# A change to a kernel

A Trainium2 kernel in raw Bass. Each change is traced through the code before it is run; then its result is given, and at the end why.

## The inputs

From the reference program:

~~~python
kernel_name = 'mk_hybrid_d2_jaxref_r8_d1c876'
~~~

The reference program's inputs, by name, type and shape:

~~~text
L0_attn_a_hidden_states: float32 [4, 512, 256]
L0_attn_a_W_in_x: float32 [512, 256]
L0_attn_a_W_in_z: float32 [512, 256]
L0_attn_a_conv_w: float32 [512, 1, 4]
L0_attn_a_conv_b: float32 [512]
L0_attn_a_W_param: float32 [1152, 512]
L0_attn_a_W_dt: float32 [32, 128]
L0_attn_a_b_dt: float32 [32]
L0_attn_a_A_log: float32 [32, 16]
L0_attn_a_D: float32 [512]
L0_attn_a_W_out: float32 [256, 512]
L0_attn_b_ln_q_g: float32 [256]
L0_attn_b_ln_q_b: float32 [256]
L0_attn_b_Wq: float32 [256, 256]
L0_attn_b_bq: float32 [256]
L0_attn_b_ln_kv_g: float32 [256]
L0_attn_b_ln_kv_b: float32 [256]
L0_attn_b_Wkv: float32 [256, 512]
L0_attn_b_bkv: float32 [512]
L0_attn_b_ln_h_g: float32 [16]
L0_attn_b_ln_h_b: float32 [16]
L0_attn_b_Wo: float32 [256, 256]
L0_attn_b_bo: float32 [256]
L0_ffn_router_w: float32 [256, 8]
L0_ffn_w_gate: float32 [8, 256, 128]
L0_ffn_w_up: float32 [8, 256, 128]
L0_ffn_w_down: float32 [8, 128, 256]
L0_ffn_sw_gate: float32 [256, 256]
L0_ffn_sw_up: float32 [256, 256]
L0_ffn_sw_down: float32 [256, 256]
L1_attn_a_q_a_w: float32 [192, 256]
L1_attn_a_q_a_ln_w: float32 [192]
L1_attn_a_q_b_w: float32 [3072, 192]
L1_attn_a_kv_a_w: float32 [1088, 256]
L1_attn_a_kv_a_ln_w: float32 [64]
L1_attn_a_kv_b_w: float32 [4096, 64]
L1_attn_a_o_w: float32 [256, 2048]
L1_attn_a_sp_q_w: float32 [256, 256]
L1_attn_a_sp_k_w: float32 [256, 256]
L1_attn_a_sp_v_w: float32 [256, 256]
L1_attn_a_sp_o_w: float32 [256, 256]
L1_attn_a_gate_w: float32 [2, 256]
L1_attn_a_gate_b: float32 [2]
L1_attn_b_Wq: float32 [256, 256]
L1_attn_b_Wk: float32 [64, 256]
L1_attn_b_Wv: float32 [64, 256]
L1_attn_b_memory: float32 [64, 64]
L1_attn_b_memory_norm: float32 [64, 1]
L1_attn_b_memory_weight: float32 [1]
L1_ffn_gate_w: float32 [16, 256]
L1_ffn_expert_gate_up: float32 [16, 352, 256]
L1_ffn_expert_down: float32 [16, 256, 176]
L1_ffn_shared_gate_up: float32 [1408, 256]
L1_ffn_shared_down: float32 [256, 704]
L1_ffn_shared_gate_vec: float32 [1, 256]
~~~

## The kernel

This version passes the check below. Parts that the changes do not touch are left out, as marked.

~~~python
from contextlib import ExitStack
import numpy as np
import concourse.bass as bass
from concourse import mybir
F32 = mybir.dt.float32
F32R = mybir.dt.float32r
U32 = mybir.dt.uint32
ALU = mybir.AluOpType
ACT = mybir.ActivationFunctionType
AX = mybir.AxisListType
P = 128
D = 256
KD = D // P
NB, L = 4, 512
T = NB * L
QT = L // P
# ... lines 17 to 20 left out
E_ = (8, 16)
TOP = (2, 4)
I_ = (128, 176)
S_ = (256, 704)
NT = tuple((e * i + s + P - 1) // P for e, i, s in zip(E_, I_, S_))
GT = (5, 7)
# ... lines 27 to 33 left out
class Count:
    def __init__(self, sem, table, name):
        self.sem, self.table, self.name = sem, table, name
# ... lines 37 to 44 left out
    def step(self, what=None):
        self.n += 1
        if what is not None:
            self.table[(self.name, what)] = (self.n, self.loop)
        return 1
    def mark(self, what):
        self.table[(self.name, what)] = (self.n, self.loop)
    def per(self, loop):
        return self.table.get((self.name, "per", loop), 1)
    def at(self, what, b=0):
        n, loop = self.table.get((self.name, what), (START + 1, None))
        return n if loop is None else b * self.per(loop) + n
    def begun(self, loop, b):
        return b * self.per(loop) + self.table.get((self.name, "begin", loop), START)
# ... lines 59 to 62 left out
        self.at, self.n = {}, 0
# ... lines 64 to 79 left out
C_FFN = [Layout(("router", KD, E_[j] + j), ("iota", 1, QT * E_[j]), ("ident", 1, P)) for j in (0, 1)]
# ... lines 81 to 98 left out
def build(nc, io, out, plan, table):
    ctx = ExitStack()
    with ctx:
        def sb(name, shape, dt=F32):
            return ctx.enter_context(nc.sbuf_tensor(name, shape, dt))
        def sem(name):
            return ctx.enter_context(nc.semaphore(name))
        x = sb("x", [P, KD, T])
# ... lines 107 to 115 left out
        bank = [ps[i // 2][:, i % 2, :] for i in range(8)]
        PE = Count(sem("tensor_done"), table, "PE")
        V = Count(sem("vector_done"), table, "V")
        A = Count(sem("scalar_done"), table, "A")
        G = Count(sem("gpsimd_done"), table, "G")
        raw_in = [sem(f"raw_in{i}") for i in range(NRAW)]
# ... lines 122 to 127 stand in the diff
        def stage_start(eng, s):
            if s:
                for other in (PE, V, A, G):
                    eng.wait_ge(other.sem, other.at(("end", s - 1)))
        def constants_in(eng, s):
# ... lines 133 to 136 left out
        def later(count, *whats):
            return max(whats, key=lambda what: table.get((count.name, what), (0, None))[0])
# ... lines 139 to 146 left out
        def cut_pieces(pool, dests, first):
            for i, (nh, hi, nl, lo, before) in enumerate(dests):
                p = first + i
                for other, count in before:
                    pool.wait_ge(other.sem, count)
# ... lines 152 to 154 left out
                if nl:
                    nc.gpsimd.tensor_tensor(lo, raw[:, p % NRAW, :nl], hi[:, 0:nl].bitcast(F32),
                                            ALU.subtract).then_inc(G.sem, G.step(("cut", p)))
# ... lines 158 to 163 left out
        def inverse(dve, b, dst, src, turned, agree=32, add=None):
            n = 32 // agree
            nc.vector.transpose(turned, src).then_inc(V.sem, V.step())
            dve.wait_ge(V.sem, V.last(b))
            of = turned.rearrange("p (c n r) -> p n c r", n=n, r=agree)[:, :, :, 0]
# ... lines 169 to 175 left out
            back = to.rearrange("p n (c r) -> p c n r", r=1).to_broadcast([P, L // 32, n, agree])
# ... lines 177 to 181 left out
            def alloc(name, shape, dt=F32):
                return space.enter_context(nc.sbuf_tensor(f"{name}_{tag}", shape, dt))
            return space, alloc
        def weights(tag, lay, alloc, lo=True):
# ... lines 186 to 201 left out
        def spread(dve, dst, of, agree=32):
            n = 32 // agree
            dve.wait_ge(V.sem, V.last())
            back = of.rearrange("p (n c r) -> p c n r", n=n, r=1).to_broadcast([P, L // 32, n, agree])
            return nc.vector.transpose(dst.rearrange("p (c n r) -> p c n r", n=n, r=agree), back)
        def columns_of(turned, agree=32):
# ... lines 208 to 222 left out
        def front_vec(dve, s, ev, psum, xc, sq, dev, roots):
            kind, b = ev[:2]
            if kind == "mean":
                dve.wait_ge(PE.sem, PE.at((s, ev)))
                for k in range(KD):
                    nc.vector.tensor_tensor(xc[:, k, :], x[:, k, b * L:(b + 1) * L], psum,
                                            ALU.subtract).then_inc(V.sem, V.step((s, ev)))
# ... lines 230 to 232 left out
            elif kind == "xn":
                dve.wait_ge(A.sem, A.at((s, ("dev", b))))
                nc.vector.reciprocal(few[:, 0, :], roots[:, 0, :]).then_inc(V.sem, V.step())
                spread(dve, dev, few[:, 0, :]).then_inc(V.sem, V.step())
                dve.wait_ge(V.sem, V.last())
                for k in range(KD):
                    nc.vector.tensor_tensor(xc[:, k, :], xc[:, k, :], dev, ALU.mult).then_inc(V.sem, V.step((s, ev)))
        def cut(pool, s, ev, hi, lo, of, before):
            for other, count in before:
                pool.wait_ge(other.sem, count)
            nc.gpsimd.tensor_copy(hi, of).then_inc(G.sem, G.step())
            pool.wait_ge(G.sem, G.last())
            nc.gpsimd.tensor_tensor(lo, of, hi.bitcast(F32), ALU.subtract).then_inc(G.sem, G.step((s, ev)))
        def mamba():
            C, W, H = C_MAMBA, W_MAMBA, H_MAMBA
            space, alloc = stage_memory()
            c = alloc("c", [P, C.n])
            WH, WL, p1, d1 = weights("w_mamba", W, alloc)
# ... lines 251 to 315 left out
            def pool(pool, s):
# ... lines 317 to 320 left out
                for ev in events:
# ... lines 322 to 329 left out
                    elif kind == "u cut":
                        m = ev[2]
                        pool.wait_ge(A.sem, A.at((s, "u hi", b, m)))
                        nc.gpsimd.tensor_tensor(UL[:, m, :], u[:, b % 2, m, :], UH[:, m, :].bitcast(F32),
                                                ALU.subtract).then_inc(G.sem, G.step((s, ev)))
                    elif kind == "y cut":
                        m = ev[2]
                        pool.wait_ge(A.sem, A.at((s, "y hi", b, m)))
                        nc.gpsimd.tensor_tensor(YL[:, m, :], y[:, m % 2, :], YH[:, m, :].bitcast(F32),
                                                ALU.subtract).then_inc(G.sem, G.step((s, ev)))
            def pe(pe, s):
# ... lines 341 to 347 left out
                for ev in events:
                    kind, b = ev[:2]
                    if kind in readers and aux_no[ev] >= len(AUX):
                        old = order[aux_no[ev] - len(AUX)]
                        count, mark = readers[old[0]]
                        count_at = count.at((s, (mark,) + old[1:])) if mark else count.at((s, old))
                        pe.wait_ge(count.sem, count_at)
# ... lines 355 to 407 left out
            def act(act, s):
                constants_in(act, s)
                nc.scalar.activation(negA[:, :], c[:, C.whole("A_log")], ACT.Exp).then_inc(A.sem, A.step((s, "exp A")))
                for ev in events:
# ... lines 412 to 414 left out
                    elif kind == "wx":
# ... lines 416 to 419 left out
                        nc.scalar.activation(pad[:, m, MK - 1:], psum(ev), ACT.Copy).then_inc(A.sem, A.step((s, ev)))
# ... lines 421 to 424 left out
                    elif kind == "u cut":
# ... lines 426 to 429 left out
                        nc.scalar.activation(UH[:, m, :], u[:, b % 2, m, :], ACT.Copy).then_inc(A.sem, A.step((s, "u hi", b, m)))
# ... lines 431 to 454 left out
                    elif kind == "y cut":
# ... lines 456 to 459 left out
                        nc.scalar.activation(YH[:, m, :], y[:, m % 2, :], ACT.Copy).then_inc(A.sem, A.step((s, "y hi", b, m)))
            def vec(dve, s):
                constants_in(dve, s)
                def after_last():
                    dve.wait_ge(V.sem, V.last())
# ... lines 465 to 468 left out
                nc.vector.tensor_scalar(negA[:, :], negA[:, :], -1.0, None, ALU.mult).then_inc(V.sem, V.step())
# ... lines 470 to 473 left out
                nc.vector.tensor_tensor(WDL[:, :, :], rate, WDH[:, :, :].bitcast(F32), ALU.subtract).then_inc(V.sem, V.step((s, "rate lo")))
                for ev in events:
# ... lines 476 to 482 left out
                    elif kind == "conv":
# ... lines 484 to 488 left out
                        nc.vector.tensor_scalar(to, pad[:, m, 0:L], c[:, C.of("conv_w", 0, m * MK, m * MK + 1)],
                                                c[:, C.of("conv_b", 0, m, m + 1)], ALU.mult, ALU.add).then_inc(V.sem, V.step())
                        for k in range(1, MK):
                            after_last()
                            nc.vector.scalar_tensor_tensor(to, pad[:, m, k:k + L], c[:, C.of("conv_w", 0, m * MK + k, m * MK + k + 1)],
                                                           to, ALU.mult, ALU.add).then_inc(V.sem, V.step((s, ev)))
                    elif kind == "one":
# ... lines 496 to 498 left out
                        nc.vector.scalar_tensor_tensor(sp_[:, 4, :], sp_[:, 3, :], -1.0, sp_[:, 1, :], ALU.add,
                                                       ALU.subtract).then_inc(V.sem, V.step())
                    elif kind == "delta":
                        dve.wait_ge(A.sem, A.at((s, "log", b)))
                        after_last()
                        nc.vector.tensor_tensor(sp_[:, 3, :], sp_[:, 0, :], sp_[:, 4, :], ALU.subtract).then_inc(V.sem, V.step())
# ... lines 505 to 509 left out
                        nc.vector.tensor_tensor(SLO[0:MH, :], sp_[:, 3, :], SHI[0:MH, :].bitcast(F32),
                                                ALU.subtract).then_inc(V.sem, V.step((s, ev)))
                    elif kind == "scan":
                        m = ev[2]
                        of, to = u[:, b % 2, m, :], y[:, m % 2, :]
                        dve.wait_ge(PE.sem, PE.at((s, ("step", b, m))))
                        dve.wait_ge(A.sem, A.at((s, "a bar", b, m)))
                        nc.vector.tensor_tensor(du, of, psum(("step", b, m)), ALU.mult).then_inc(V.sem, V.step((s, ("du", b, m))))
                        dve.wait_ge(PE.sem, PE.at((s, ("B", b, m))))
                        after_last()
                        nc.vector.tensor_tensor(bu, du, param(("B", b, m)), ALU.mult).then_inc(V.sem, V.step((s, ("bu", b, m))))
                        after_last()
                        nc.vector.tensor_tensor_scan(hs, ab[:, m % 2, :], bu, 0.0, ALU.mult, ALU.add).then_inc(V.sem, V.step((s, ev)))
                        dve.wait_ge(PE.sem, PE.at((s, ("C", b, m))))
                        after_last()
                        nc.vector.tensor_tensor(y1, hs, param(("C", b, m)), ALU.mult).then_inc(V.sem, V.step((s, ("y1", b, m))))
                        after_last()
                        nc.vector.scalar_tensor_tensor(y1, of, c[:, C.of("Dp", 0, m, m + 1)], y1, ALU.mult,
# ... lines 528 to 533 left out
                        nc.vector.tensor_tensor(to, y1, zs[:, m, :], ALU.mult).then_inc(V.sem, V.step((s, ("gated", b, m))))
# ... lines 535 to 540 left out
        def ffn(j):
            E, top, nt, gt = E_[j], TOP[j], NT[j], GT[j]
            NE = E + j
            NR = nt if j else E * I_[j] // P
            NG = nt // gt
# ... lines 546 to 550 left out
            XH = alloc("xn_hi", [P, KD, T], F32R)
            XL = alloc("xn_lo", [P, KD, T], F32R)
            CT = alloc("combine", [P, T], F32R)
            WH = alloc("w_hi", [P, 2, gt, TW + P], F32R)
            WL = alloc("w_lo", [P, 2, gt, TW], F32R)
            HH = alloc("h_hi", [P, 3, L], F32R)
            HL = alloc("h_lo", [P, 3, L], F32R)
            lg = alloc("logits", [P, QT, NE])[:, :, :]
            pr = alloc("probs", [P, QT, E])[:, :, :]
            mask = alloc("mask", [P, QT, E])[:, :, :]
            eq = alloc("eq", [P, QT, E])[:, :, :]
            cw = alloc("cw", [P, QT, P])[:, :, :]
            cwr = alloc("cw_whole", [P, QT, NE])[:, :, :]
            st = alloc("gate_exp", [P, QT])[:, :]
            top8 = alloc("top8", [P, QT, 8])[:, :, :]
# ... lines 566 to 571 stand in the diff
            space.close()
            iota = c[:, C.whole("iota")].rearrange("p (q e) -> p q e", q=QT)
            seq = [(g, ch, t) for g in range(NG) for ch in range(NB) for t in range(gt)]
            N = len(seq)
            WEIGHTS, ROUTE = bank[4], bank[5]
            chain = (("mean", "squared"), ("var", "dev"), ("xn", "xn cut"), ("logits", "exp", "shares"), ("chosen",), ("combine",),
                     ("turned",))
            before = [[] for _ in range(N + 2)]
            begin = [(kind, 0) for kinds in chain[:3] for kind in kinds] + [("logits", 0), ("exp", 0)]
            begin += [("mean", 1), ("squared", 1), ("up", 0), ("silu", 0), ("up", 1), ("silu", 1), ("shares", 0), ("chosen", 0), ("combine", 0), ("turned", 0)]
            for b in range(1, NB):
                for step, kinds in enumerate(chain):
                    i = b * gt - len(chain) + step
# ... lines 585 to 592 left out
            for i in range(N + 2):
                if 1 < i < N:
                    events += [("up", i), ("silu", i)]
                if 0 < i <= N:
                    events += [("hi", i - 1), ("lo", i - 1)]
                if i < N:
                    events += [("weights", i), ("h", i)]
                events += before[i]
                if i >= 2:
                    events.append(("down", i - 2))
                    if seq[i - 2][2] == gt - 1:
                        events.append(("added", i - 2))
            route = [ev for ev in events if ev[0] in ("mean", "var", "logits", "turned")]
            route_no = {ev: n for n, ev in enumerate(route)}
            def wp(i, k, part):
                g, _, t = seq[i]
                o = KD * 2 * P + k * P if part == "down" else (k * 2 + (part == "up")) * P
# ... lines 610 to 615 stand in the diff
                stage_start(sp, s)
                sp.dma_start(c[:, :], io[f"c_ffn{j}"]).then_inc(c_in, 16)
                send_pieces(sp, pieces, first[s], ahead(s))
            def pool(pool, s):
                stage_start(pool, s)
                def piece(t):
                    g, i = divmod(t, gt)
                    before = [(PE, PE.at((s, ("down", (g - 1) * NB * gt - 1))))] if g >= 2 else []
                    cut_pieces(pool, [(TW + P, WH[:, g % 2, i, :], TW, WL[:, g % 2, i, :], before)], first[s] + t)
                due = {}
                for t in range(gt, nt):
                    g, i = divmod(t, gt)
                    due[(g - 1) * NB * gt + 3 + 3 * i] = t
                piece(0)
                for ev in events:
                    kind, b = ev
                    if kind == "xn cut":
                        cut(pool, s, ev, XH[:, :, b * L:(b + 1) * L], XL[:, :, b * L:(b + 1) * L], xc[:, :, :],
                            [(V, V.at((s, ("xn", b))))])
                        if b == 0:
                            for t in range(1, gt):
                                piece(t)
                    elif kind == "lo":
                        pool.wait_ge(A.sem, A.at((s, ("hi", b))))
                        nc.gpsimd.tensor_tensor(HL[:, b % 3, :], hb[:, b % 2, :], HH[:, b % 3, :].bitcast(F32),
                                                ALU.subtract).then_inc(G.sem, G.step((s, ev)))
                        if b in due:
                            piece(due[b])
            def pe(pe, s):
                for ev in events:
# ... lines 646 to 651 stand in the diff
                        front_pe(pe, s, ev, ROUTE, sq).then_inc(PE.sem, PE.step((s, ev)))
                    elif kind == "logits":
                        if b == 0:
                            constants_in(pe, s)
                        pe.wait_ge(V.sem, V.at((s, ("xn", b))))
                        for q in range(QT):
                            for k in range(KD):
                                last = nc.tensor.matmul(ROUTE[:, q * NE:(q + 1) * NE], xc[:, k, q * P:(q + 1) * P],
                                                        c[:, C.of("router", k)], start=k == 0, stop=k == KD - 1)
                        last.then_inc(PE.sem, PE.step((s, ev)))
                    elif kind == "turned":
                        pe.wait_ge(V.sem, V.at((s, ("combine", b))))
                        for q in range(QT):
                            last = nc.tensor.transpose(ROUTE[:, q * P:(q + 1) * P], cw[:, q, :], c[:, C.whole("ident")])
                        last.then_inc(PE.sem, PE.step((s, ev)))
                    elif kind == "up":
                        i = b
                        g, ch, t = seq[i]
                        if ch == 0:
                            pe.wait_ge(G.sem, G.at(("cut", first[s] + g * gt + t)))
                        if g == 0 and t == 0:
                            pe.wait_ge(G.sem, G.at((s, ("xn cut", ch))))
                        if i >= 2:
                            pe.wait_ge(V.sem, V.at((s, "gated", i - 2)))
                        for part, bk in (("gate", i % 2), ("up", 2 + i % 2)):
                            for k in range(KD):
                                wh, wl = wp(i, k, part)
                                last = mm3(bank[bk], wh, wl, XH[:, k, ch * L:(ch + 1) * L],
                                           XL[:, k, ch * L:(ch + 1) * L], k == 0, k == KD - 1)
                            last.then_inc(PE.sem, PE.step((s, part, i)))
# ... lines 682 to 689 stand in the diff
                            nc.tensor.matmul(WEIGHTS, WH[:, g % 2, t, TW:TW + P], CT[:, ch * L:(ch + 1) * L],
                                             start=True, stop=True).then_inc(PE.sem, PE.step((s, "weights", i)))
                    elif kind == "down":
                        i = b
                        g, ch, t = seq[i]
                        pe.wait_ge(G.sem, G.at((s, ("lo", i))))
                        if t == 0 and i >= gt:
                            pe.wait_ge(V.sem, V.at((s, ("added", i - 1))))
                        for m in range(KD):
                            wh, wl = wp(i, m, "down")
                            last = mm3(bank[6 + m], wh, wl, HH[:, i % 3, :], HL[:, i % 3, :], t == 0, t == gt - 1)
                        last.then_inc(PE.sem, PE.step((s, ev)))
            def act(act, s):
                for ev in events:
# ... lines 704 to 709 stand in the diff
                        if j:
                            nc.scalar.activation(st, lg[:, :, E], ACT.Exp, scale=-1.0).then_inc(A.sem, A.step((s, ev)))
                    elif kind == "silu":
                        i = b
                        act.wait_ge(PE.sem, PE.at((s, "gate", i)))
                        if i >= 2:
                            act.wait_ge(V.sem, V.at((s, "gated", i - 2)))
                        nc.scalar.activation(sg[:, i % 2, :], bank[i % 2], ACT.Silu).then_inc(A.sem, A.step((s, ev)))
                    elif kind == "hi":
                        i = b
                        act.wait_ge(V.sem, V.at((s, ("h", i))))
# ... lines 721 to 726 stand in the diff
                for ev in events:
                    kind, b = ev
                    if ev == ("logits", 0):
                        constants_in(dve, s)
                        nc.vector.memset(cw, 0.0).then_inc(V.sem, V.step())
                    if kind in ("mean", "var", "xn"):
# ... lines 733 to 735 left out
                        front_vec(dve, s, ev, ROUTE, xc, sq, dev, roots)
                    elif kind == "logits":
                        dve.wait_ge(PE.sem, PE.at((s, ev)))
                        lgp = ROUTE[:, 0:QT * NE].rearrange("p (q e) -> p q e", q=QT)
# ... lines 740 to 743 left out
                        nc.vector.tensor_tensor(lg[:, :, 0:E], lgp[:, :, 0:E], idf[:, :, 0:1].to_broadcast([P, QT, E]),
                                                ALU.subtract).then_inc(V.sem, V.step((s, ev)))
                    elif kind == "shares":
# ... lines 747 to 751 left out
                        nc.vector.tensor_tensor(pr, pr, idf[:, :, 2:3].to_broadcast([P, QT, E]), ALU.mult).then_inc(V.sem, V.step((s, ev)))
                    elif kind == "chosen":
# ... lines 754 to 763 left out
                        for k in range(top):
                            after_last()
                            nc.vector.tensor_tensor(eq if k else mask, iota, idf[:, :, k:k + 1].to_broadcast([P, QT, E]),
# ... lines 767 to 770 left out
                    elif kind == "combine":
                        after_last()
                        nc.vector.tensor_tensor(mask, mask, pr, ALU.mult).then_inc(V.sem, V.step())
# ... lines 774 to 778 left out
                        nc.vector.tensor_tensor(cwr[:, :, 0:E], mask, idf[:, :, 2:3].to_broadcast([P, QT, E]),
                                                ALU.mult).then_inc(V.sem, V.step())
                        if j:
                            nc.vector.tensor_scalar(idf[:, :, 3], st, 1.0, None, ALU.add).then_inc(V.sem, V.step())
                            after_last()
                            nc.vector.reciprocal(cwr[:, :, E], idf[:, :, 3]).then_inc(V.sem, V.step())
                        after_last()
# ... lines 786 to 792 stand in the diff
                    elif kind == "h":
                        i = b
                        dve.wait_ge(A.sem, A.at((s, ("silu", i))))
                        dve.wait_ge(PE.sem, PE.at((s, "up", i)))
                        if i >= 2:
                            dve.wait_ge(G.sem, G.at((s, ("lo", i - 2))))
# ... lines 799 to 808 stand in the diff
                        dve.wait_ge(PE.sem, PE.at((s, ("down", b))))
                        nc.vector.tensor_tensor(x[:, :, ch * L:(ch + 1) * L], x[:, :, ch * L:(ch + 1) * L],
                                                ps[3][:, :, :], ALU.add).then_inc(V.sem, V.step((s, ev)))
            return {"sync": sync, "pool": pool, "pe": pe, "act": act, "vec": vec, "pieces": nt}
        AUXB = (3, 4, 5, 7)
        SCORES = (0, 1, 2)
        class Heads:
# ... lines 816 to 859 left out
            def schedule(self, begin, end, reader):
                for g in range(self.NG):
                    n = g + 1
                    if n < self.NG:
                        mx, had = self.maxima(n), 0
                        for pos, count in ((0, 1), (1, 3), (3, 3), (4, 2), (6, 2), (7, 2), (9, 3)):
                            self.slots[g][pos] = mx[had:had + count] + self.slots[g][pos]
                            had += count
# ... lines 868 to 962 left out
            def act(self, act, s, ev):
# ... lines 964 to 973 left out
                elif kind == "eq":
                    g, t = ev[1:]
                    act.wait_ge(PE.sem, PE.at((s, ev)))
                    nc.scalar.activation(self.QS[:, g % 2, t, :], self.psum(ev), ACT.Copy).then_inc(A.sem, A.step((s, ev)))
                elif kind == "v":
# ... lines 979 to 983 left out
                    nc.scalar.activation(self.VA[:, b % 2, q, :, 0:self.width], of, ACT.Copy).then_inc(A.sem, A.step((s, ev)))
# ... lines 985 to 989 left out
                elif kind == "sums":
                    g = ev[1]
                    act.wait_ge(PE.sem, PE.at((s, ("pv", g, QT - 1))))
                    if g >= 2:
                        act.wait_ge(V.sem, V.at((s, "turned", g - 2)))
                    nc.scalar.activation(self.OS[:, g % 2, :], bank[6], ACT.Copy).then_inc(A.sem, A.step((s, ev)))
# ... lines 996 to 1003 left out
            def vec(self, dve, s, ev, turned):
# ... lines 1005 to 1016 left out
                elif kind == "norm":
# ... lines 1018 to 1020 left out
                    nc.vector.transpose(turned, self.OS[:, g % 2, :]).then_inc(V.sem, V.step((s, "turned", g)))
# ... lines 1022 to 1025 left out
                    nc.vector.tensor_tensor(blocks[:, :, 0:width], blocks[:, :, 0:width],
                                            few[:, 0, :].rearrange("p (c r) -> p c r", r=1).to_broadcast([P, L // 32, width]),
                                            ALU.mult).then_inc(V.sem, V.step())
# ... lines 1029 to 1031 left out
                    nc.vector.transpose(self.REC[:, g % 2, :], turned).then_inc(V.sem, V.step((s, ev)))
# ... lines 1033 to 1040 left out
        def rotary():
            C, W, H = C_ROT, W_ROT, H_ROT
            space, alloc = stage_memory()
            c = alloc("c", [P, C.n])
            WH, WL, p1, d1 = weights("w_rotary", W, alloc)
# ... lines 1046 to 1059 left out
            turned, cm, sm, t0, t1, sqh, norm = (flat[:, i * L:(i + 1) * L] for i in range(7))
# ... lines 1061 to 1105 left out
            def pe(pe, s):
                heads.s, heads.last_piece, ready = s, first[s] + npieces - 1, False
                for ev in events:
# ... lines 1109 to 1114 left out
                    if kind not in ("mean", "var") and not ready:
                        constants_in(pe, s)
                        pe.wait_ge(G.sem, G.at(("cut", first[s] + len(p1) - 1)))
# ... lines 1118 to 1165 left out
            def act(act, s):
                for ev in events:
# ... lines 1168 to 1188 left out
                    elif kind == "rot":
# ... lines 1190 to 1194 left out
                        nc.scalar.activation(rc[:, i // 2, :], psum(ev), ACT.Copy).then_inc(A.sem, A.step((s, ev)))
# ... lines 1196 to 1208 left out
            def pool(pool, s):
                pool_loads(pool, s)
                for ev in events:
# ... lines 1212 to 1218 left out
                    elif kind == "head scaled":
                        i = ev[2]
                        pool.wait_ge(V.sem, V.at((s, ("head spread", b, i))))
                        nc.gpsimd.tensor_tensor(rc[:, i // 2, :], rc[:, i // 2, :], z[:, i // 2, :], ALU.mult).then_inc(G.sem, G.step((s, ev)))
# ... lines 1223 to 1225 left out
            def vec(dve, s):
                def after_last():
                    dve.wait_ge(V.sem, V.last())
                def begin():
# ... lines 1230 to 1237 left out
                    nc.vector.tensor_tensor(BVR[32:33, :], c[32:33, C.whole("bv")], BVR[32:33, :].bitcast(F32),
                                            ALU.subtract).then_inc(V.sem, V.step((s, "bias rows")))
                for ev in events:
# ... lines 1241 to 1247 left out
                    elif kind == "power":
# ... lines 1249 to 1251 left out
                        nc.vector.tensor_tensor(some[:, 1, :], columns_of(sq[:, 0, :])[:, 0, :], some[:, 0, :], ALU.mult).then_inc(V.sem, V.step())
                        after_last()
                        nc.vector.tensor_tensor(some[:, 1, :], some[:, 1, :], some[:, 0, :], ALU.mult).then_inc(V.sem, V.step((s, ev)))
                    elif kind == "xn":
# ... lines 1256 to 1261 left out
                        nc.vector.tensor_tensor(some[:, 2, :], some[:, 2, :], some[:, 0, :], ALU.mult).then_inc(V.sem, V.step())
                        spread(dve, dev, some[:, 2, :]).then_inc(V.sem, V.step())
                        spread(dve, norm, roots[:, 1, :]).then_inc(V.sem, V.step())
                        after_last()
                        for k in range(KD):
                            nc.vector.tensor_tensor(xc[:, k, :], xc[:, k, :], dev, ALU.mult).then_inc(V.sem, V.step((s, ev)))
                        for m_, t_ in ((cm, "cos"), (sm, "sin")):
                            nc.vector.scalar_tensor_tensor(m_, norm, SD ** -0.25, c[:, C.whole(t_)], ALU.mult,
                                                           ALU.mult).then_inc(V.sem, V.step((s, "turning", b)))
                        if b == 0:
                            begin()
                    elif kind == "qk":
# ... lines 1274 to 1280 left out
                        nc.vector.scalar_tensor_tensor(t0, psum(ev), bias, cm, ALU.add, ALU.mult).then_inc(V.sem, V.step())
                        nc.vector.scalar_tensor_tensor(t1, psum(ev), bias, sm, ALU.add, ALU.mult).then_inc(V.sem, V.step((s, ev)))
# ... lines 1283 to 1288 left out
                    elif kind == "head spread":
# ... lines 1290 to 1292 left out
                        spread(dve, z[:, i // 2, :], few[:, :, :].rearrange("p n c -> p (n c)"), SD).then_inc(V.sem, V.step((s, ev)))
# ... lines 1294 to 1302 left out
        def pattern():
            C, W, H = C_PAT, W_PAT, H_PAT
            space, alloc = stage_memory()
            c = alloc("c", [P, C.n])
            WH, WL, p1, d1 = weights("w_pattern", W, alloc)
# ... lines 1308 to 1314 left out
            turned = alloc("o_turned", [P, L])[:, :]
# ... lines 1316 to 1358 left out
            def pe(pe, s):
                heads.s, heads.last_piece, ready = s, first[s] + npieces - 1, False
                for ev in events:
# ... lines 1362 to 1367 left out
                    if kind not in ("mean", "var") and not ready:
                        constants_in(pe, s)
                        pe.wait_ge(G.sem, G.at(("cut", first[s] + len(p1) - 1)))
# ... lines 1371 to 1409 left out
            def act(act, s):
                for ev in events:
# ... lines 1412 to 1418 left out
                    elif kind == "qk":
# ... lines 1420 to 1422 left out
                        nc.scalar.activation(CH[:, ev[2], :], psum(ev), ACT.Copy).then_inc(A.sem, A.step((s, "hi", ev)))
# ... lines 1424 to 1436 left out
            def vec(dve, s):
                def after_last():
                    dve.wait_ge(V.sem, V.last())
                def begin():
# ... lines 1441 to 1443 left out
                    nc.vector.tensor_tensor(gd[:, 0:KD], gw[:, :, 0], gw[:, :, 1], ALU.subtract).then_inc(V.sem, V.step())
                    gb = C.at["gateb"][0]
                    nc.vector.tensor_tensor(gd[:, KD:KD + 1], c[:, gb:gb + 1], c[:, gb + 1:gb + 2], ALU.subtract).then_inc(V.sem, V.step())
# ... lines 1447 to 1450 left out
                    nc.vector.tensor_tensor(GWL[:, :, :], wide, GWH[:, :, :].bitcast(F32), ALU.subtract).then_inc(V.sem, V.step((s, "gate cut")))
                for ev in events:
# ... lines 1453 to 1464 left out
                    elif kind == "gate spread":
# ... lines 1466 to 1469 left out
                        spread(dve, gt_[:, b % 2, :], few[:, 0, :]).then_inc(V.sem, V.step((s, ev)))
                        after_last()
                    elif kind == "qk":
                        i = ev[2]
                        dve.wait_ge(A.sem, A.at((s, "hi", ev)))
                        nc.vector.tensor_tensor(CL[:, i, :], psum(ev), CH[:, i, :].bitcast(F32), ALU.subtract).then_inc(V.sem, V.step((s, ev)))
                    elif kind == "out":
# ... lines 1477 to 1480 left out
                        nc.vector.tensor_tensor(gated[:, m, :], psum(ev), gt_[:, b % 2, :], ALU.mult).then_inc(V.sem, V.step((s, ev)))
# ... lines 1482 to 1484 left out
        def latent():
            C, W = C_LAT, W_LAT
            space, alloc = stage_memory()
            c = alloc("c", [P, C.n])
            WH, WL, p1, d1 = weights("w_latent", W, alloc)
# ... lines 1490 to 1521 left out
            turned = {"kp": kt_, "qp": qt_}
# ... lines 1523 to 1635 left out
            def pool(pool, s):
# ... lines 1637 to 1639 left out
                for ev in events:
                    kind = ev[0]
                    if kind in ("kp", "qp"):
# ... lines 1643 to 1646 left out
                        nc.gpsimd.tensor_tensor(to, rope_in, c[:, C.whole("cos")], ALU.mult).then_inc(G.sem, G.step((s, "rope read", ev)))
                        pool.wait_ge(swapped, 64 * (n + 1))
                        nc.gpsimd.tensor_tensor(swap, swap, c[:, C.whole("sin")], ALU.mult).then_inc(G.sem, G.step())
                        pool.wait_ge(G.sem, G.last())
                        nc.gpsimd.tensor_tensor(to, to, swap, ALU.add).then_inc(G.sem, G.step((s, "rope", ev)))
                    elif kind in ("xn cut", "mid cut"):
# ... lines 1653 to 1660 left out
                        nc.gpsimd.tensor_tensor(lo[:, :, :], xc[:, :, :], hi[:, :, :].bitcast(F32),
                                                ALU.subtract).then_inc(G.sem, G.step((s, ev)))
                        if ev == ("xn cut", 0):
                            cut_pieces(pool, d1[ahead(s):], first[s] + ahead(s))
                    elif kind == "mid squared":
                        pool.wait_ge(A.sem, A.at((s, ("mid", ev[1], 2))))
                        nc.gpsimd.tensor_tensor(sq[:, :, :], xc[:, :, :], xc[:, :, :], ALU.mult).then_inc(G.sem, G.step())
                        nc.gpsimd.tensor_tensor(dev, lat, lat, ALU.mult).then_inc(G.sem, G.step((s, ev)))
# ... lines 1669 to 1814 left out
            def act(act, s):
                for ev in events:
# ... lines 1817 to 1824 left out
                    elif kind == "mid":
                        b, m = ev[1:]
                        act.wait_ge(PE.sem, PE.at((s, ev)))
                        nc.scalar.activation(xc[:, m, :] if m < 2 else lat, bank[slot(ev)], ACT.Copy).then_inc(A.sem, A.step((s, ev)))
# ... lines 1829 to 1833 left out
                    elif kind == "tokens":
                        b = ev[1]
                        act.wait_ge(PE.sem, PE.at((s, ev)))
                        nc.scalar.activation(VT[:, b % 2, :, :], bank[slot(ev)].rearrange("p (q d) -> p q d", d=P)[:, :, 0:64],
                                             ACT.Copy).then_inc(A.sem, A.step((s, ev)))
# ... lines 1839 to 1842 left out
                    elif kind in ("kp", "qp"):
# ... lines 1844 to 1850 left out
                        nc.scalar.activation(rope_in, bank[slot(ev)], ACT.Copy).then_inc(A.sem, A.step((s, ev)))
                    elif kind == "bias":
                        act.wait_ge(PE.sem, PE.at((s, ev)))
                        nc.scalar.activation(MR_[:, ev[1] % 2, :], bank[slot(ev)], ACT.Copy).then_inc(A.sem, A.step((s, ev)))
# ... lines 1855 to 1859 left out
                    elif kind == "sums":
# ... lines 1861 to 1864 left out
                        nc.scalar.activation(ctx_, bank[6], ACT.Copy).then_inc(A.sem, A.step())
                        nc.scalar.activation(DN, bank[7], ACT.Copy).then_inc(A.sem, A.step((s, ev)))
                    elif kind == "swap":
                        act.wait_ge(V.sem, V.at((s, ("turn", ev[1]))))
                        for q in range(4):
                            to, of = slice(32 * q, 32 * q + 32), slice(32 * (q ^ 1), 32 * (q ^ 1) + 32)
                            nc.scalar.activation(sums[to, 0, :], turn_[of, :].rearrange("p (c r) -> p c r", r=32)[:, :, 0],
                                                 ACT.Copy).then_inc(A.sem, A.step((s, ev)))
            def vec(dve, s):
                def after_last():
                    dve.wait_ge(V.sem, V.last())
                def begin():
# ... lines 1877 to 1881 left out
                    nc.vector.tensor_tensor(gd[:, 0:KD], gw[:, :, 1], gw[:, :, 0], ALU.subtract).then_inc(V.sem, V.step())
                    gb = C.at["gateb"][0]
                    nc.vector.tensor_tensor(gd[:, KD:KD + 1], c[:, gb + 1:gb + 2], c[:, gb:gb + 1], ALU.subtract).then_inc(V.sem, V.step())
# ... lines 1885 to 1890 left out
                    nc.vector.tensor_tensor(GWL[:, :, :], wide, GWH[:, :, :].bitcast(F32), ALU.subtract).then_inc(V.sem, V.step())
                def spread(dst, of):
# ... lines 1893 to 1895 left out
                for ev in events:
                    kind = ev[0]
                    if kind == "mean":
                        b = ev[1]
                        dve.wait_ge(PE.sem, PE.at((s, ev)))
                        for k in range(KD):
                            nc.vector.tensor_tensor(xc[:, k, :], x[:, k, b * L:(b + 1) * L], bank[slot(ev)],
                                                    ALU.subtract).then_inc(V.sem, V.step((s, ev)))
# ... lines 1904 to 1906 left out
                    elif kind == "xn":
                        dve.wait_ge(A.sem, A.at((s, ("dev", ev[1]))))
                        nc.vector.reciprocal(few[:, 0, :], roots[:, 0, :]).then_inc(V.sem, V.step())
                        spread(dev, few[:, 0, :]).then_inc(V.sem, V.step())
                        after_last()
                        for k in range(KD):
                            nc.vector.tensor_tensor(xc[:, k, :], xc[:, k, :], dev, ALU.mult).then_inc(V.sem, V.step((s, ev)))
                        if ev[1] == 0:
                            begin()
                    elif kind == "composed":
# ... lines 1917 to 1925 left out
                        nc.vector.tensor_tensor(lo, of, hi.bitcast(F32), ALU.subtract).then_inc(V.sem, V.step((s, ev)))
# ... lines 1927 to 1929 left out
                    elif kind == "scale":
                        dve.wait_ge(A.sem, A.at((s, ("mid dev", ev[1]))))
                        nc.vector.reciprocal(few[:, :, :], roots[:, 1:3, :]).then_inc(V.sem, V.step())
                        spread(sq[:, 0, :], few[:, 0, :]).then_inc(V.sem, V.step())
                        spread(dev, few[:, 1, :]).then_inc(V.sem, V.step())
                        after_last()
                        nc.vector.scalar_tensor_tensor(lat, lat, c[:, C.whole("kvln")], dev, ALU.mult, ALU.mult).then_inc(V.sem, V.step())
                        for k in range(2):
                            nc.vector.scalar_tensor_tensor(xc[:, k, :], xc[:, k, :], c[:, C.of("qln", 0, k, k + 1)], sq[:, 0, :],
                                                           ALU.mult, ALU.mult).then_inc(V.sem, V.step((s, ev)))
# ... lines 1940 to 2036 left out
        def grouped():
            C, W, H = C_GRP, W_GRP, H_GRP
# ... lines 2039 to 2041 left out
            WH, WL, p1, d1 = weights("w_grouped", W, alloc)
# ... lines 2043 to 2047 left out
            turned = alloc("o_turned", [P, L])[:, :]
# ... lines 2049 to 2204 left out
                def after_last():
                    dve.wait_ge(V.sem, V.last())
# ... lines 2207 to 2306 left out
def host_ffn(j, arrays, put):
    E, I, S, nt = E_[j], I_[j], S_[j], NT[j]
# ... lines 2309 to 2321 left out
    NE = E + j
# ... lines 2323 to 2515 left out
def kernel(**inputs):
# ... lines 2517 to 2531 left out
    table = {}
# ... lines 2533 to 2537 left out
~~~

## The check

Each version is built for the chip and then run in the instruction-level simulator with its race detector on. The run must end, and the outputs must be finite and agree with the reference within bounds. A version can fail by a data race, a semaphore race, a deadlock, NaN or inf, wrong values, a read of memory that it has not written, or a refusal by the build. The simulator fills memory that was never written with NaN and refuses most reads of bytes that still belong to an earlier tile.

## Change 1, to the kernel above

~~~diff
--- before.py
+++ after.py
@@ -122,6 +122,10 @@
         kept, fetched = sem("gated_pattern_kept"), sem("gated_pattern_fetched")
         comp_in, comp_out_in = sem("composed_inputs_in"), sem("composed_outputs_in")
         swapped = sem("rope_halves_swapped")
+        NSPREAD = 3
+        rows_kept, spread_in = sem("combine_rows_kept"), [sem(f"combine_spread_in{i}") for i in range(NSPREAD)]
+        combine_rows = nc.dram_tensor("combine_rows", (E_[1] + 1, T), F32, kind="Internal").ap()
+        rows_stored, spreads = [0], [0] * NSPREAD
         gated_pattern = nc.dram_tensor("gated_pattern", (P, KD, T), F32, kind="Internal").ap()
         x_in, c_in, stored = [sem(f"x_in{b}") for b in range(NB)], sem("c_in"), sem("stored")
         raws, c_loads = [0], [0]
@@ -566,6 +570,8 @@
             idx = alloc("idx", [P, QT, 8], U32)
             idf = alloc("idf", [P, QT, 8])[:, :, :]
             dummy = alloc("dummy", [P, 1])[:, :]
+            RW = alloc("combine_whole", [P, L])[:, :]
+            SPREAD = alloc("combine_spread", [P, NSPREAD, L])[:, :, :]
             sg = alloc("silu", [P, 2, L])[:, :, :]
             ga = alloc("gated", [P, L])[:, :]
             hb = alloc("h", [P, 2, L])
@@ -610,6 +616,14 @@
                 return WH[:, g % 2, t, o:o + P], WL[:, g % 2, t, o:o + P]
             def routed(i):
                 return seq[i][0] * gt + seq[i][2] < NR
+            def by_matmul(i):
+                return routed(i) and seq[i][0] == 0
+            def by_dma(i):
+                return routed(i) and seq[i][0] > 0
+            def experts_of(i):
+                r0 = (seq[i][0] * gt + seq[i][2]) * P
+                owner = [min((r0 + p) // I_[j], NE - 1) for p in range(P)]
+                return [(e, owner.index(e), owner.index(e) + owner.count(e)) for e in sorted(set(owner))]
             def sync(sp, s):
                 pieces = [(io[f"w_ffn{j}"][t], TW + P) for t in range(nt)]
                 send_pieces(sp, pieces, first[s], 0, ahead(s))
@@ -646,6 +660,8 @@
                     kind, b = ev
                     if ev in route_no and route_no[ev]:
                         pe.wait_ge(V.sem, V.at((s, route[route_no[ev] - 1])))
+                        if route[route_no[ev] - 1][0] == "turned":
+                            pe.wait_ge(A.sem, A.at((s, route[route_no[ev] - 1])))
                     if kind in ("mean", "var"):
                         if kind == "var":
                             pe.wait_ge(A.sem, A.at((s, ("squared", b))))
@@ -682,8 +698,8 @@
                     elif kind == "weights":
                         i = b
                         g, ch, t = seq[i]
-                        if routed(i):
-                            if g == 0 and t == 0:
+                        if by_matmul(i):
+                            if t == 0:
                                 pe.wait_ge(V.sem, V.at((s, ("turned", ch))))
                             if i:
                                 pe.wait_ge(V.sem, V.at((s, ("h", i - 1))))
@@ -704,6 +720,14 @@
                     kind, b = ev
                     if kind in ("squared", "dev"):
                         front_act(act, s, ev, xc, sq, roots)
+                    elif kind == "turned":
+                        act.wait_ge(PE.sem, PE.at((s, ev)))
+                        if rows_stored[0]:
+                            act.wait_ge(rows_kept, 16 * rows_stored[0])
+                        nc.scalar.activation(RW[64:64 + NE, :], ROUTE[64:64 + NE, :], ACT.Copy).then_inc(A.sem, A.step((s, ev)))
+                        act.wait_ge(A.sem, A.at((s, ev)))
+                        act.dma_start(combine_rows[0:NE, b * L:(b + 1) * L], RW[64:64 + NE, :]).then_inc(rows_kept, 16)
+                        rows_stored[0] += 1
                     elif kind == "exp":
                         act.wait_ge(V.sem, V.at((s, ("logits", b))))
                         nc.scalar.activation(pr, lg[:, :, 0:E], ACT.Exp).then_inc(A.sem, A.step((s, ev)))
@@ -721,6 +745,15 @@
                         if i >= 3:
                             act.wait_ge(PE.sem, PE.at((s, ("down", i - 3))))
                         nc.scalar.activation(HH[:, i % 3, :], hb[:, i % 2, :], ACT.Copy).then_inc(A.sem, A.step((s, ev)))
+                        n = i + NSPREAD
+                        if n < N and by_dma(n):
+                            act.wait_ge(rows_kept, 16 * rows_stored[0])
+                            ch = seq[n][1]
+                            for e, p0, p1 in experts_of(n):
+                                act.dma_start(SPREAD[p0:p1, n % NSPREAD, :], combine_rows[e:e + 1, ch * L:(ch + 1) * L].to_broadcast([p1 - p0, L])
+                                              ).then_inc(spread_in[n % NSPREAD], 16)
+                                spreads[n % NSPREAD] += 16
+                            table[(s, "spread", n)] = spreads[n % NSPREAD]
             def vec(dve, s):
                 def after_last():
                     dve.wait_ge(V.sem, V.last())
@@ -786,7 +819,8 @@
                         nc.vector.tensor_copy(cw[:, :, 0:NE].bitcast(F32R), cwr[:, :, 0:NE]).then_inc(V.sem, V.step())
                         after_last()
                         nc.vector.tensor_tensor(cw[:, :, NE:2 * NE], cwr[:, :, 0:NE], cw[:, :, 0:NE],
-                                                ALU.subtract).then_inc(V.sem, V.step((s, ev)))
+                                                ALU.subtract).then_inc(V.sem, V.step())
+                        nc.vector.tensor_copy(cw[:, :, 64:64 + NE], cwr[:, :, 0:NE]).then_inc(V.sem, V.step((s, ev)))
                     elif kind == "turned":
                         dve.wait_ge(PE.sem, PE.at((s, ev)))
                         nc.vector.tensor_copy(CT[:, b * L:(b + 1) * L], ROUTE).then_inc(V.sem, V.step((s, ev)))
@@ -799,10 +833,14 @@
                         after_last()
                         nc.vector.tensor_tensor(ga if routed(i) else hb[:, i % 2, :], sg[:, i % 2, :], bank[2 + i % 2],
                                                 ALU.mult).then_inc(V.sem, V.step((s, "gated", i)))
-                        if routed(i):
+                        if by_matmul(i):
                             after_last()
                             dve.wait_ge(PE.sem, PE.at((s, "weights", i)))
                             nc.vector.tensor_tensor(hb[:, i % 2, :], ga, WEIGHTS, ALU.mult).then_inc(V.sem, V.step())
+                        elif by_dma(i):
+                            after_last()
+                            dve.wait_ge(spread_in[i % NSPREAD], table[(s, "spread", i)])
+                            nc.vector.tensor_tensor(hb[:, i % 2, :], ga, SPREAD[:, i % NSPREAD, :], ALU.mult).then_inc(V.sem, V.step())
                         V.mark((s, ev))
                     elif kind == "added":
                         ch = seq[b][1]
~~~

### Trace

1. Hunks in order.
 - Top: semaphores `rows_kept` and three `spread_in`; DRAM `combine_rows` of (17, 2048); counters.
 - ffn tiles: `RW` [128, 512], 2 KiB; `SPREAD` [128, 3, 512], 6 KiB.
 - Helpers: `by_matmul`, `by_dma`, `experts_of`.
 - PE route: an extra wait on A after a `turned` entry.
 - PE `weights`: only group 0 keeps the matmul.
 - ACT `turned`: copies `ROUTE[64:64+NE]` to `RW`, then stores it by DMA.
 - ACT `hi`: issues spread DMAs for n = i+3.
 - Vector `combine`: a third copy, to `cw` columns 64 up.
 - Vector `h`: multiplies by `SPREAD` for groups past 0.

2. Shapes. NT is 10 for j=0 and 28 for j=1; GT is 5 and 7. N is 2·4·5 = 40 and 4·4·7 = 112. NR is 8 for j=0 and `nt` = 28 for j=1. `by_dma` covers j=0 n=20.. with t<3, and j=1 n=28..111. For j=1 tile 7, r0 = 896: rows 896..1023 over 176 give expert 5 for p 0..127 (880..1055), one segment. Tile 8, r0 = 1024: expert 5 up to row 1055, so p 0..31, and expert 6 for 32..127. The last tile starts at 3456; `min` clamps to 16, the shared column E of `cwr`. Expert bounds are sound and `combine_rows` has 17 rows.

3. `cw` columns. Width is 128; 0:17, 17:34 and 64:81 do not overlap. The new copy reads `cwr`, whose writers lie before the `after_last()` ahead of the first `cw` copy. It writes columns disjoint from its neighbour. The step `(s, ev)` moved to the last instruction, so PE's wait on `("combine", b)` covers it. Did PE finish reading the old `cw`? The Vector `logits` event of the next block waits for PE `logits`, which PE issues after the previous `turned`. Closed.

4. CT now holds nonzero rows from 64 up (64..80 for j=1), which the group 0 matmul multiplies by the selector columns `TW:TW+P`. The selector's rows 64 up are built in left-out host lines. The printed lines show no fault.

5. Spread slot reuse. At `hi` i, ACT has waited `V.at((s, ("h", i)))`, a mark taken after the multiply that read `SPREAD[:, i % 3]`. It then fills n = i+3, the same slot. For i=17, n=20, slot 2: `h` 17 is done. i=109 gives n=112, stopped by `n < N`. Closed by that wait.

6. Spread counts. Two segments in one slot add 32, and Vector waits for the cumulative total in `table[(s, "spread", n)]`. The next fill of that slot starts only after Vector passed that total, so no partial increments of two fills mix. The Trainium skill's DMA page warns of two DMAs sharing a semaphore when a smaller count is waited for; here the whole sum is waited for. The returned dictionary lists act before vec; the call order is left out.

7. DRAM rows. Block b=3, j=0: the chain runs at positions 8..14, so `turned` 3 lies before `hi` 17, the first spread. For j=1 it lies at 20, before `hi` 25. At that time `rows_stored` includes all four, and `act.wait_ge(rows_kept, 16 * rows_stored[0])` stands before every read. A later stage's store waits for PE `turned`, behind Vector's combine, behind all earlier `h`, which consumed every spread. The store itself follows `act.wait_ge(A.sem, ...)` on the copy, and `RW` is rewritten only after the earlier store has landed. No DRAM race.

8. Operands. The ACT output starts at partition 64 and covers 8 or 17 partitions; the source is PSUM, which ScalarE may read. DMAs go DRAM to SBUF with a repeated source, which is permitted. Space grows by 8 KiB; `NRAW` is left out, so the total cannot be formed.

9. PE reuse of ROUTE. After `turned` b, the next route entry waits for both V and A on it. No PE write meets either reader. After block 3, the next stage waits for each engine's end count.

10. Remaining question: the two readers of ROUTE, bank 5. Vector `turned` has only `dve.wait_ge(PE.sem, PE.at((s, ev)))` and then reads all 128 partitions of the bank. ACT `turned` has `act.wait_ge(PE.sem, PE.at((s, ev)))`, perhaps a `rows_kept` wait, then reads partitions 64..80 of the same bank. Both are released by the same PE increment. For b=0, `rows_stored` is 0 in the first ffn stage, so there is not even a DMA wait between them.

11. Is there a hidden order? ACT never waits for Vector's `("turned", b)`, and Vector never waits for ACT's. The last common event is Vector's combine, before PE's transposes. The quadrant 64..95 of bank 5 is thus read by two engines at once. The Trainium skill's PSUM page states that ScalarE-read with VectorE-read on one bank and quadrant raises `PSUM_COLLISION`, reads against reads included, and returns wrong data. Elsewhere the kernel separates such readers: `scan` waits for `a bar` before it reads the step bank, and pattern `qk` waits for `hi`. Group 0's silu and gating use different banks.

12. Deadlock. ACT `turned` needs PE, which needs the Vector combine earlier in the same event list. PE's new A wait is for an ACT event earlier in the list. The wait added before the spread DMAs is only for stores already issued. No cycle.

13. Weighing: slots, rows and counts are ordered. The unordered pair is the ACT and Vector reads of ROUTE in each `turned` event, which start together on every block. The forecast is a PSUM bank conflict; the doubt is whether the detector counts two reads.

Verdict before the run: it fails with a data race (chance of passing: 40 in 100).

### Result

The version failed with a data race.

~~~text
PsumBankConflict: PSUM bank conflict (core 0): Activation READ(ps2) and the earlier DVE READ(ps2) both use PSUM bank 5, partitions 64-95, and nothing orders them: the earlier instruction is DVE instruction #269 and engine Activation is only synchronized with DVE instructions through #268.
Prior Instruction I-30914 : DVE TensorCopy wait:S[tensor_done]>=4110 out=[dt.float32r@combine_2_set:[[2048, 128], [1, 512]]] in=[dt.float32@ps2_set+512:[[1024, 128], [1, 512]]]  update:S[vector_done]++1
Current Instruction I-23901 : ACT Activation wait:S[tensor_done]>=4110 out=[dt.float32@combine_whole_2_set+32768:[[512, 8], [1, 512]]] in=[dt.float32@ps2_set+66048:[[1024, 8], [1, 512]], 0, 1, 0] func=ActivationFunctionType.Copy  update:S[scalar_done]++1
~~~

## Trying a fix

Steps 10 and 11 found it: both `turned` readers wait for the same `tensor_done` count, 4110. DVE instruction #269 copies bank 5 into `combine_2`; Activation, synchronized only through #268, reads 8 partitions of that bank from 64 into `combine_whole_2`. The repair must order these two reads.

~~~diff
--- before.py
+++ after.py
@@ -723,4 +723,5 @@
                     elif kind == "turned":
                         act.wait_ge(PE.sem, PE.at((s, ev)))
+                        act.wait_ge(V.sem, V.at((s, ev)))
                         if rows_stored[0]:
                             act.wait_ge(rows_kept, 16 * rows_stored[0])
~~~

The scalar engine now reads `ROUTE` only after the Vector copy has completed, for every block and both ffn kinds. PE already waits for both readers before it writes the bank again. Vector's `turned` needs only PE and earlier events, so no cycle arises, and no counter moves. The risk left is a second fault behind the first: the spread DMAs, or the left-out selector rows that meet the new nonzero rows of `CT`. The printed orders there look closed. Chance of passing: 82 in 100.

The patched version passed the check.

The run confirms that one wait, Scalar behind Vector's `turned` copy, cures the fault; nothing was run on a chip. It gives up the overlap of the two reads. The PE wait kept beside it adds no order, since Vector's copy already waits for that count. The forecast's "PE already waits for both readers" is shown within a stage. For the last block, PE's last `down` events wait for `lo`, which waits for Scalar's `hi`, which waits for Vector's `h`, so they come after both readers; that the next stage's first write follows them in PE's program rests on left-out lines.

## Why change 1 failed

The deciding rule is stated by the Trainium skill's PSUM page and enforced by the check: two engines may not use one bank × 32-partition quadrant unordered, reads against reads included. Before the change, Vector's copy was the only printed reader of the transposed result, so its wait on PE and PE's wait on Vector sufficed. By that page a chip would be harmed if the reads overlap: `PSUM_COLLISION` and wrong data. Not run on a chip.

The trace in hindsight. The forecast was right, decided by steps 10 and 11. The result settles the doubt in step 13: the detector does count two reads.

Step 10: "reads partitions 64..80" holds for `NE` = 17; the reported stage has `NE` = 8, so 64..71.
Step 11: "The last common event is Vector's combine" is false: it is PE's `turned` increment, as step 10 itself says.
Step 13: "start together on every block" is false: after the first store ACT also waits for `rows_kept`. The pair stays unordered all the same.

Step 4 (selector rows), step 6 (call order) and step 7 (chain positions) rested on left-out lines. Step 9's "the next stage waits for each engine's end count" is not shown for PE in `ffn`. The pass of the patched version supports these conclusions in the simulator only.

To carry over. When a change adds a second engine's access to a PSUM bank, check that any two accesses by different engines to one 32-partition quadrant of it, reads included, are ordered with each other, whichever addresses they touch. A shared wait on the producer, and a later writer that waits for both, do not order two readers.
